# A change to a kernel

A Trainium2 kernel in raw Bass. Each change is traced through the code before it is run; then its result is given, and at the end why.

## The inputs

From the reference program:

~~~python
kernel_name = 'mk_metaformer_d1_conv_nchw128_r2_27ddea'
_drawn_inputs = setup_inputs
def setup_inputs(seed: int=0):
    np.random.seed(seed)
    _w = jnp.asarray
    def _rec_inputs():
        import jax
        import jax.numpy as jnp
        _gk = jax.random.key(seed)
        x = -7.109e-05 + 0.9999 * jax.random.normal(jax.random.fold_in(_gk, 1), (8, 64, 128, 128), jnp.float32)
        return x
    x = _rec_inputs()
    def _L0_conv_setup():
        import jax, jax.numpy as jnp
        import numpy as np
        C = 64
        GROUPS = 8
        EPS = 1e-05
        key = jax.random.key(seed)
        ks = jax.random.split(key, 7)
        x = jax.random.normal(ks[0], (8, C, 128, 128), dtype=jnp.float32)
        gn_w = jax.random.normal(ks[1], (C,), dtype=jnp.float32) * 0.02 + 1.0
        gn_b = jax.random.normal(ks[2], (C,), dtype=jnp.float32) * 0.02
        w1 = jax.random.normal(ks[3], (C, C), dtype=jnp.float32) * (1.0 / np.sqrt(C))
        b1 = jax.random.normal(ks[4], (C,), dtype=jnp.float32) * 0.02
        w2 = jax.random.normal(ks[5], (C, C), dtype=jnp.float32) * (1.0 / np.sqrt(C))
        b2 = jax.random.normal(ks[6], (C,), dtype=jnp.float32) * 0.02
        return {'x': x, 'gn_w': gn_w, 'gn_b': gn_b, 'w1': w1, 'b1': b1, 'w2': w2, 'b2': b2}
    _L0_conv_all = _L0_conv_setup()
    _L0_conv_in = {k: v for k, v in _L0_conv_all.items() if k in ('gn_w', 'gn_b', 'w1', 'b1', 'w2', 'b2')}
    del _L0_conv_all
    def _L0_ffn_setup():
        import jax, jax.numpy as jnp
        import numpy as np
        B, S, D, E, H, O, K = (256, 1024, 64, 32, 256, 64, 8)
        key = jax.random.key(seed)
        k0, k1, k2, k3 = jax.random.split(key, 4)
        x = jax.random.normal(k0, (B, S, D), dtype=jnp.float32)
        gate_w = jax.random.normal(k1, (E, D), dtype=jnp.float32) * (1.0 / np.sqrt(D))
        gate_b = jnp.zeros((E,), dtype=jnp.float32)
        weight1 = jax.random.uniform(k2, (E, D + 1, H), dtype=jnp.float32, minval=-1.0, maxval=1.0) * (1.0 / np.sqrt(D + 1))
        weight2 = jax.random.uniform(k3, (E, H + 1, O), dtype=jnp.float32, minval=-1.0, maxval=1.0) * (1.0 / np.sqrt(H + 1))
        return {'x': x, 'gate_w': gate_w, 'gate_b': gate_b, 'weight1': weight1, 'weight2': weight2}
    _L0_ffn_all = _L0_ffn_setup()
    _L0_ffn_in = {k: v for k, v in _L0_ffn_all.items() if k in ('gate_w', 'gate_b', 'weight1', 'weight2')}
    del _L0_ffn_all
    return {'x': x, 'L0_conv_gn_w': _L0_conv_in['gn_w'], 'L0_conv_gn_b': _L0_conv_in['gn_b'], 'L0_conv_w1': _L0_conv_in['w1'], 'L0_conv_b1': _L0_conv_in['b1'], 'L0_conv_w2': _L0_conv_in['w2'], 'L0_conv_b2': _L0_conv_in['b2'], 'L0_ffn_gate_w': _L0_ffn_in['gate_w'], 'L0_ffn_gate_b': _L0_ffn_in['gate_b'], 'L0_ffn_weight1': _L0_ffn_in['weight1'], 'L0_ffn_weight2': _L0_ffn_in['weight2']}
def setup_inputs(seed=0):
    import zlib
    import numpy as np
    out = dict(_drawn_inputs(seed))
    spreads = {'L0_ffn_gate_b': (0.0, 0.8)}
    factors = {'L0_conv_gn_w': 7.238,
     'L0_conv_gn_b': 8.0,
     'L0_conv_b1': 21.524,
     'L0_conv_b2': 5.331,
     'L0_ffn_gate_w': 8.0,
     'L0_ffn_weight1': 8.0,
     'L0_ffn_weight2': 8.0}
    for name, (base, spread) in spreads.items():
        noise = np.random.default_rng([zlib.crc32(name.encode()), seed]).standard_normal(out[name].shape)
        drawn = base * np.exp(spread * noise) if base else spread * noise
        out[name] = jnp.asarray(drawn.astype(out[name].dtype))
    for name, factor in factors.items():
        out[name] = (out[name] * factor).astype(out[name].dtype)
    return out
~~~

## The kernel

This version passes the check below. Parts that the changes do not touch are left out, as marked.

~~~python
from contextlib import ExitStack
import concourse.bass as bass
from concourse import mybir
F32 = mybir.dt.float32
F32R = mybir.dt.float32r
U32 = mybir.dt.uint32
ALU = mybir.AluOpType
ACT = mybir.ActivationFunctionType
AX = mybir.AxisListType
P = 128
C = 64
HALVES = 2
NB = 8
PIX = 128 * 128
HW = PIX // HALVES
CH = 512
SUB = 256
UN = 2 * CH
NU = HW // UN
NG = NU // 2
NE = 32
K = 8
HID = 256
EPS_C = 1e-6
EPS = 1e-5
GN_GROUP = 8
GATHERS = K * NE // P
PASSES = ((0, 6), (6, 8))
ADDS = ((0, 3), (3, 6), (6, 7), (7, 8))
SCATTERS = tuple((b, g) for b0 in (0, 3) for g in range(2) for b in range(b0, b0 + 3)) + ((6, 0), (7, 0), (6, 1), (7, 1))
PIECES = 4
PIECE = HW // 2 // PIECES
RING = 6
CAND = PIECES * K
MRG = 2 * CAND + PIECES
SQC = 3
C_JOBS = {(0, 0): 0, (0, 1): 1, (0, 2): 2, (1, 0): 3, (2, 0): 4, (2, 1): 5, (2, 2): 6, (3, 0): 7}
S_JOBS = {(4, 0): 0, (4, 1): 1, (4, 2): 2, (5, 0): 3, (5, 1): 4, (5, 2): 5, (6, 0): 6, (6, 1): 7}
L_JOBS = {(1, 1): 0, (1, 2): 1, (3, 1): 2, (3, 2): 3}
E_JOBS = {(7, 1): 0, (7, 2): 1}
M_JOB = (7, 0)
L_UNITS = (0, 1, 4, 5)
VALUES_AT = {1: 0, 2: 1, 3: 2, 4: 3}
PLACES_AT = {2: 0, 3: 1, 4: 2, 5: 3}
EXPLOG_AT = {3: 0, 4: 1, 5: 2, 6: 3}
LATE_ADDS = (6, 7)
DIAGS_AT, PAIR_AT, NORM_AT = (1, 2, 3), (2, 4, 5), (4, 5, 6)
def jobs_of(it):
    p1, tl = it + 1 < NB, 1 <= it <= NB
    jobs = {}
    if p1:
        jobs.update({at: ("C", k) for at, k in C_JOBS.items()})
        jobs.update({at: ("S", k) for at, k in S_JOBS.items()})
    if tl:
        jobs[M_JOB] = ("M", it - 1)
        if it < NB:
            jobs.update({at: ("L", k) for at, k in L_JOBS.items()})
    if it == NB - 1:
        jobs.update({at: ("E", k) for at, k in E_JOBS.items()})
    if it == NB:
        jobs.update({(0, k): ("E", k) for k in (2, 3)})
    return jobs
def job_count(it, kind, k):
    before = sum(len(jobs_of(i)) for i in range(-1, it))
    order = [jobs_of(it)[at] for at in sorted(jobs_of(it))]
    return before + order.index((kind, k)) + 1
def scaled(t, k):
    if t < NB - 1:
        return job_count(t + 1, "L", k)
    return job_count(NB - 1 + k // 2, "E", k)
def mean_count(n, k):
    return k // 2 + 1 if n == 0 else NG + 2 * (n - 1) + k // 4 + 1
def mk_metaformer_kernel(nc, x, gn_w, gn_b, w1T, b1, w2T, b2, gateT, gate_b, e_w1, e_w2, e_b2, *outs):
    ctx = ExitStack()
    with ctx:
        def sb(name, shape, dt=F32):
            return ctx.enter_context(nc.sbuf_tensor(name, shape, dt))
        def banks(name, n=1):
            return ctx.enter_context(nc.psum_tensor(name, [P, n * CH], F32))
        def sem(name):
            return ctx.enter_context(nc.semaphore(name))
        xs = [sb(f"xs{i}", [P, HW]) for i in range(2)]
        us = [sb(f"us{i}", [P, HW]) for i in range(2)]
        lg = sb("lg", [P, RING * PIECE])
        hid = sb("hid", [P, UN])
        tok = [sb(f"tok{i}", [P, HALVES, 8, C]) for i in range(2)]
        sqc = sb("sqc", [P, SQC * UN])
        sqx = sb("sqx", [P, 2 * UN])
        junk = sb("junk", [P, UN], mybir.dt.bfloat16)
        ident = sb("ident", [P, P])
        stat_w = sb("stat_w", [P, 8, 32])
        spread = sb("spread", [P, 16 * 64], F32R)
        second = sb("second", [P, 1])
        gsel = sb("gsel", [P, P])
        w1bd = sb("w1bd", [P, P])
        w1n = [sb(f"w1n{i}", [P, P]) for i in range(2)]
        cen = w1n[1]
        w2bd = sb("w2bd", [P, P])
        gbd = sb("gbd", [P, C])
        gcen = sb("gcen", [P, C])
# ... lines 101 to 105 left out
        rowoff = sb("rowoff", [P, 1])
        hi = sb("hi", [P, SUB], F32R)
        mean_s = sb("mean_s", [P, SUB], F32R)
        rstd_s = sb("rstd_s", [P, SUB], F32R)
        rstd2_s = sb("rstd2_s", [P, SUB], F32R)
        lnv, y0, ta, tb = (sb(n, [P, SUB]) for n in ("lnv", "y0", "ta", "tb"))
# ... lines 112 to 123 left out
        top_i = sb("top_i", [P, CAND], U32)
        top_hi = sb("top_hi", [P, CAND], U32)
# ... lines 126 to 141 left out
        def batches(ap):
            return ap.rearrange("p (b g c) -> p b g c", b=NB, g=GATHERS)
        rows_all = batches(sqc[:, 0:NB * GATHERS * C])
        zs = batches(sqc[:, 2 * CH:2 * CH + NB * GATHERS * C])
        ones = gsel
        ew1 = us[0][0:C + 1, :].rearrange("d (e n) -> d e n", e=NE)
        ew2 = xs[0][:, 0:NE * 2 * C].rearrange("p (e k o) -> p e k o", e=NE, k=2)
        eb2 = gbd[0:NE, :]
        eq = xs[0][:, HW // 2:HW].rearrange("p (b f i) -> p b f i", b=NB, f=GATHERS)
        late = lg[:, 2 * PIECE:4 * PIECE]
        pool_f = late[0:C + 1, 0:NE * NB + 3 * NB]
        zsq = [eq[:, 6:8].rearrange("p b f i -> p (b f i)"), late[:, CH:2 * CH]]
        diags = [eq[:, 7 - p % 2].rearrange("p f i -> p (f i)") for p in range(3)] + [late[:, 2 * CH:3 * CH]]
        hg = us[1][:, 0:4 * CH]
        ht = us[1][:, 4 * CH:5 * CH]
        eot = us[1][:, 5 * CH:7 * CH]
        zc = us[1][:, 7 * CH:9 * CH].rearrange("p (b g c) -> p b g c", b=NB, g=GATHERS)
        id2 = gcen
        eb2t = w1n[0][:, 0:NE]
        bc, cv = banks("bc", 2), banks("cv", 2)
        tl, st1, st2 = banks("tl", 2), banks("st1"), banks("st2")
        lgp, pt = tl[:, 0:CH], tl[:, CH:2 * CH]
        first_banks = [bc, cv]
        bc_of = [bc[:, 0:CH], bc[:, CH:2 * CH]]
        pc, pd = cv[:, 0:CH], cv[:, CH:2 * CH]
        gn_p = bc[:, 0:2]
        gnb_p = bc[:, 2:3]
        mrg_p = bc[:, CH:CH + 4 * MRG]
        h_banks, add_banks = (st1[:], pt, pd, pc), (st1[:], pc)
        w_in, x_in = sem("w_in"), [sem(f"x_in{m}") for m in range(NG)]
        const_p, const_v, const_d, const_t = sem("const_p"), sem("const_v"), sem("const_d"), sem("const_t")
        sumx_done, mean_ready, mean_steps = sem("sumx_done"), sem("mean_ready"), sem("mean_steps")
        bc_filled, bc_used = sem("bc_filled"), sem("bc_used")
        sqc_done, sumsq_done = sem("sqc_done"), sem("sumsq_done")
# ... lines 176 to 180 left out
        e_done, lcopy_done, t_done, tok_done = (sem(n) for n in ("e_done", "lcopy_done", "t_done", "tok_done"))
# ... lines 182 to 196 left out
        pxr_done, eq_ready, z_done, add_done, row_ready = (
            sem(n) for n in ("pxr_done", "eq_ready", "z_done", "add_done", "row_ready"))
        pex_done, ebias_ready = sem("pex_done"), sem("ebias_ready")
        pool_steps, const_steps = sem("pool_steps"), sem("const_steps")
        x_h = x.rearrange("b c (h m n) -> b h c m n", h=HALVES, m=NG)
        out_ts = [o.rearrange("(h u p t) c -> u p h (t c)", h=HALVES, u=NU, p=P) for o in outs]
        RSTD_STEPS, GN_STEPS, LN2_STEPS, TOP_STEPS, MRG_STEPS = 4, 7, 5, 11, 11
        def unit(buf, u, ring=NU):
            j = u % ring
            return buf[:, UN * j:UN * (j + 1)]
        def half_chunk(buf, u, h, sl):
            return buf[C * h:C * h + C, UN * u + CH * sl:UN * u + CH * sl + CH]
        bc_l = bc[:].rearrange("p (sl i r) -> p i sl r", sl=2, i=2)
        def place(b, i):
            return PIECE * ((PIECES * b + i) % RING)
        def piece(b, i):
            return lg[:, place(b, i):place(b, i) + PIECE]
        def used(eng, it, kind, k):
            eng.wait_ge(bc_used, job_count(it, kind, k))
        def wait(eng, s, value):
            if value > 0:
                eng.wait_ge(s, value)
        class Steps:
            def __init__(self, eng, s, base):
                self.eng, self.sem, self.base, self.n = eng, s, base, 0
            def __call__(self, ins):
                self.n += 1
                ins.then_inc(self.sem, 1)
                self.eng.wait_ge(self.sem, self.base + self.n)
        def newton(link, v, y, a, eps):
            link(nc.vector.scalar_tensor_tensor(out=a, in0=v, scalar=eps, in1=y, op0=ALU.add, op1=ALU.mult))
            link(nc.vector.scalar_tensor_tensor(out=a, in0=a, scalar=-0.5, in1=y, op0=ALU.mult, op1=ALU.mult))
# ... lines 229 to 231 left out
            def load(b, m, slot):
                for h in range(HALVES):
                    sp.dma_start(xs[slot][C * h:C * h + C, 2 * UN * m:2 * UN * (m + 1)], x_h[b, h, :, m, :]).then_inc(x_in[m], 16)
# ... lines 235 to 250 left out
            def load_weights(part):
                e = slice(NE // 8 * part, NE // 8 * (part + 1))
                if part == 0:
                    sp.wait_ge(grp_done, 7 * NG)
                    sp.dma_start(eb2, e_b2).then_inc(ew_in, 16)
                sp.dma_start(ew1[:, e], e_w1[:, e]).then_inc(ew_in, 16)
                sp.dma_start(ew2[:, e], e_w2[:, e]).then_inc(ew_in, 16)
            def store(b, u):
                sp.wait_ge(tok_done, NU * b + u + 1)
                sp.dma_start(out_ts[b][u], tok[u % 2][:].rearrange("p h t c -> p h (t c)")).then_inc(stored[u % 2], 16)
# ... lines 261 to 278 left out
        def _(pe):
            def sum_group(dst, src, m, ring, first):
                for sub in range(2):
                    for w in range(2):
                        for sl in range(2):
                            c, q, col = 2 * w + sl, 2 * m + sub, UN * ((2 * m + w) % ring) + CH * sl + SUB * sub
                            mm = pe.matmul(dst[32 * c:32 * c + 32], stat_w[:, q, :], src[:, col:col + SUB],
                                           start=first and m == 0 and sub == 0, stop=True, skip_group_check=True)
                return mm
            def conv1(b, par, u):
                if u == 0:
                    pe.wait_ge(w1n_ready, 2 * b + 1)
                wait(pe, x1_done, NU * b + u)
                for h, sl in ((0, 0), (1, 1), (0, 1), (1, 0)):
                    r = slice(C * h, C * h + C)
                    mm = pe.matmul(cv[C * sl:C * sl + C, CH * h:CH * h + CH], w1n[par][r, r], half_chunk(us[par], u, h, sl),
                                   start=True, stop=True)
                mm.then_inc(c_done, 1)
            def conv2(b, u):
                pe.wait_ge(h_done, NU * b + u + 1)
                for sl, h in ((0, 0), (1, 1), (0, 1), (1, 0)):
                    r = slice(C * sl, C * sl + C)
                    mm = pe.matmul(cv[C * h:C * h + C, CH * sl:CH * sl + CH], w2bd[r, r], hid[r, CH * h:CH * h + CH],
                                   start=True, stop=True)
                mm.then_inc(d_done, 1)
            def tokens(b, par, u):
                pe.wait_ge(x1_done, NU * b + u + 1)
                wait(pe, tok_done, NU * b + u)
                wait(pe, lcopy_done, NU * b + u)
                for k in range(8):
                    mm = pe.transpose(tl[:, P * k:P * k + P], unit(xs[par], u)[:, k:UN:8], ident[:])
                mm.then_inc(t_done, 1)
            def logits(b, par, u):
                pe.wait_ge(tok_done, NU * b + u + 1)
                for sl in range(2):
                    for sub in range(2):
                        for h in range(2):
                            c, col = 2 * sub + h, UN * u + CH * sl + SUB * sub
                            mm = pe.matmul(lgp[NE * c:NE * c + NE, SUB * sl:SUB * sl + SUB], gcen[:, NE * h:NE * h + NE],
                                           xs[par][:, col:col + SUB], start=True, stop=True)
                mm.then_inc(e_done, 1)
            def x1_sums(b, par, m):
                if m == 0:
                    wait(pe, var2_ready, b)
                if m == 2 and b == NB - 1:
                    pe.wait_ge(var2_ready, NB)
                pe.wait_ge(x1_done, NU * b + 2 * m + 2)
                sum_group(st2[:, 0:SUB], xs[par], m, NU, True)
            def x1_square_sums(b, m):
                pe.wait_ge(sqx_done, NU * b + 2 * m + 2)
                sum_group(st2[:, SUB:2 * SUB], sqx, m, 2, False).then_inc(grp_done, 1)
            def x_sums(n, m):
                if m == 0:
                    wait(pe, rstd_ready, n)
                pe.wait_ge(x_in[m], 32 * (n + 1))
                mm = sum_group(st1[:, 0:SUB], xs[n % 2], m, NU, True)
                if m % 2 == 1:
                    mm.then_inc(sumx_done, 1)
            def first_x_sums(m):
                pe.wait_ge(x_in[m], 32)
                wait(pe, mean_ready, m)
                sum_group(st2[:, 0:SUB], xs[0], m, NU, True).then_inc(sumx_done, 1)
            def xc_square_sums(n, m):
                pe.wait_ge(sqc_done, NU * n + 2 * m + 2)
                sum_group(st1[:, SUB:2 * SUB], sqc, m, SQC, n == 0).then_inc(sumsq_done, 1)
            def spread_at(it, at):
                if at in jobs_of(it):
                    spread_stat(it, *jobs_of(it)[at])
            def spread_stat(it, kind, k):
                n, t, out = it + 1, it - 1, bc
                if kind == "L" and k == 0:
                    pe.wait_ge(rstd2_ready, t + 1)
                if kind == "L" and k == 2 and it == NB - 1:
                    pe.wait_ge(eq_ready, 1)
                if kind == "E":
                    pe.wait_ge(rstd2_ready, NB + k // 2)
                if kind == "C":
                    pe.wait_ge(mean_ready, mean_count(n, k))
                    if n == 0:
                        pe.wait_ge(const_v, 2)
                if kind == "S" and k == 0:
                    pe.wait_ge(rstd_ready, n + 1)
                if it >= 0 and (kind, k) == jobs_of(it)[min(jobs_of(it))]:
                    pe.wait_ge(w1n_ready, 2 * min(it + 1, NB))
                if it < 0:
                    out = first_banks[k % 2]
                    wait(pe, bc_used, job_count(it, kind, k) - 2)
                else:
                    wait(pe, bc_used, job_count(it, kind, k) - 1)
                if kind == "M":
                    pe.wait_ge(cnd4_ready, k + 1)
                    if it == NB - 1:
                        pe.wait_ge(eq_ready, 3)
                    pe.matmul(mrg_p, fold[:].rearrange("p g e -> p (g e)"), cnd4[:].rearrange("p r c -> p (r c)"),
                              start=True, stop=True).then_inc(bc_filled, 1)
                    return
                for i in range(2):
                    for sl in range(2):
                        if kind in ("L", "E"):
                            u = L_UNITS[k] + 2 * i
                            c, w = 2 * (u % 2) + sl, 4 * C * (u // 2)
                            weights, stat = spread[32 * c:32 * c + 32, w:w + 4 * C:2], rstd2_s
                        else:
                            c, w = 2 * (k % 2) + sl, 2 * C * (2 * (k // 2) + i)
                            weights, stat = spread[32 * c:32 * c + 32, w:w + 2 * C], mean_s if kind == "C" else rstd_s
                        mm = pe.matmul(out[:, CH * sl + SUB * i:CH * sl + SUB * i + SUB], weights,
                                       stat[32 * c:32 * c + 32, :], start=True, stop=True)
                mm.then_inc(bc_filled, 1)
            def norm_sums(n):
                pe.wait_ge(gnred_ready, 2 * (n + 1))
                if n == 0:
                    pe.wait_ge(const_p, 2)
                    pe.wait_ge(w_in, 16 * 18)
                pe.matmul(gn_p, gsel[:], gs[:], start=True, stop=True).then_inc(gnps_done, 1)
            def norm_bias(n):
                pe.wait_ge(gnbias_ready, n + 1)
                pe.matmul(gnb_p, w1bd[:], gt[:, 7:8], start=True, stop=True).then_inc(gnps_done, 1)
            def step(it, s):
                par, n = it % 2, it + 1
# ... lines 398 to 457 left out
            def pool_rows(b0, b1):
                for b in range(b0, b1):
                    for g in range(GATHERS):
                        mm = pe.matmul(pc[0:C, NE * b:NE * b + NE], zs[:, b, g, :], esel[:],
                                       start=(g == 0), stop=(g == GATHERS - 1))
                mm.then_inc(pool_done, 1)
            def spread_pixels(p):
                pe.wait_ge(diag_ready, p + 1)
                pe.wait_ge(bc_used, job_count(7, "L", 1) if p == 0 else job_count(7, "L", 3) if p < 3 else job_count(8, "M", 7))
                wait(pe, eq_ready, p - 1)
                pe.matmul(bc_of[p % 2], ones[:], diags[p], start=True, stop=True).then_inc(pxr_done, 1)
            pe.wait_ge(const_v, 1)
            prologue()
# ... lines 471 to 474 left out
            def experts_in(p):
                pe.wait_ge(z_ready, p + 1)
                if p == 0:
                    pe.wait_ge(x1_done, NU * NB)
                pool_rows(*PASSES[p])
            def experts_up(p):
                pe.wait_ge(pooled_ready, p + 1)
                if p == 0:
                    pe.wait_ge(ebias_ready, 1)
                    pe.wait_ge(tok_done, NU * NB)
                else:
                    pe.wait_ge(row_ready, 2)
                for e in range(NE):
                    grp, slot = e // 4, e % 4
                    mm = pe.matmul(h_banks[grp // 2][32 * slot:32 * slot + 32, HID * (grp % 2):HID * (grp % 2) + HID],
                                   pool_f[:, NB * e:NB * e + 32], ew1[:, e, :], start=True, stop=True, skip_group_check=True)
                    if e % 8 == 7:
                        mm.then_inc(l1_done, 1)
            def experts_turn(p):
                for i in range(4):
                    pe.wait_ge(gelu_done, 4 * p + i + 1)
                    for k in range(4):
                        mm = pe.transpose(h_banks[i][:, P * k:P * k + P], hg[:, CH * i + P * k:CH * i + P * k + P], ident[:])
                    mm.then_inc(t2_done, 1)
            def experts_down(p):
                pe.wait_ge(ht_ready, 4 * p + 4)
                for e in range(0, NE, 2):
                    for k in range(2):
                        for par in range(2):
                            col = 32 * (2 * (e // 4) + k) + NB * ((e + par) % 4)
                            mm = pe.matmul(pd[C * par:C * par + C, NB * (e // 2):NB * (e // 2) + NB], ew2[:, e + par, k, :],
                                           ht[:, col:col + NB], start=(k == 0), stop=(k == 1), skip_group_check=True)
                mm.then_inc(l2_done, 1)
            def expert_rows(p):
                b0, b1 = PASSES[p]
                pe.wait_ge(eo_ready, p + 1)
                for b in range(b0, b1):
                    mm = pe.matmul(pt[:, C * (b - b0):C * (b - b0) + C], eot[:, P * b:P * b + P], id2[:], start=True, stop=True)
                mm.then_inc(ob_done, 1)
            def add_rows(p):
                pe.wait_ge(z_done, p + 1)
                pe.wait_ge(eq_ready, 3 + p)
                for i in (2 * p, 2 * p + 1):
                    for b in range(*ADDS[i]):
                        for g in range(GATHERS):
                            col = GATHERS * C * (b - ADDS[i][0]) + C * g
                            for f in range(GATHERS):
                                mm = pe.matmul(add_banks[i % 2][:, col:col + C], eq[:, b, f, P * g:P * g + P], zc[:, b, f, :],
                                               start=(f == 0), stop=(f == GATHERS - 1))
                    mm.then_inc(add_done, 1)
# ... lines 525 to 549 left out
        def _(act):
            def rsqrt_start(v, ln, y, eps, ln_done, y_ready, count):
                nc.scalar.activation(ln, v, ACT.Ln, bias=eps).then_inc(ln_done, 1)
                act.wait_ge(ln_done, count)
                nc.scalar.activation(y, ln, ACT.Exp, scale=-0.5).then_inc(y_ready, 1)
            def token_rsqrt(part, b0, b1):
                act.wait_ge(rvar_ready, part + 1)
                n = slice(GATHERS * b0, GATHERS * b1)
                rsqrt_start(tr[:, 1, n], tr[:, 3, n], tr[:, 2, n], 0.0, rln_done, ry_ready, part + 1)
            def relu(b, par, u):
                act.wait_ge(c_done, NU * b + u + 1)
                wait(act, d_done, NU * b + u)
                if u == 0:
                    act.wait_ge(w1n_ready, 2 * (b + 1))
                nc.scalar.activation(hid[:], cv[:], ACT.Relu, bias=b1n[:, par:par + 1]).then_inc(h_done, 1)
            def token_copy(b, u):
                act.wait_ge(t_done, NU * b + u + 1)
                wait(act, stored[u % 2], 16 * ((NU * b + u) // 2))
                nc.scalar.activation(tok[u % 2][:].rearrange("p h t c -> p t h c"),
                                     tl[:].rearrange("p (t h c) -> p t h c", t=8, h=2), ACT.Copy).then_inc(tok_done, 1)
            def logits_copy(b, u):
                act.wait_ge(e_done, NU * b + u + 1)
                i = PIECES * b + u // 2
                if i >= RING:
                    act.wait_ge(expl_done, i - RING + 1)
                col = place(b, u // 2) + CH * (u % 2)
                nc.scalar.activation(lg[:, col:col + CH], lgp, ACT.Copy).then_inc(lcopy_done, 1)
            def square_x1(b, par, u):
                act.wait_ge(x1_done, NU * b + u + 1)
                wait(act, grp_done, NG * b + u // 2)
                nc.scalar.activation(unit(sqx, u, 2), unit(xs[par], u), ACT.Square).then_inc(sqx_done, 1)
            def square_at(it, at):
                if at in jobs_of(it):
                    square_stat(it, *jobs_of(it)[at])
            def square_stat(it, kind, k):
                n = it + 1
                if kind == "C":
                    used(act, it, kind, k)
                    wait(act, sumsq_done, NG * n + (k - 1) // 2 if k >= SQC else NG * n)
                    nc.scalar.activation(unit(sqc, k, SQC), unit(us[n % 2], k), ACT.Square).then_inc(sqc_done, 1)
                if kind == "S":
                    used(act, it, kind, k)
# ... lines 592 to 596 left out
            def explog(t, i):
                act.wait_ge(top_ready, PIECES * t + i + 1)
                nc.scalar.activation(piece(t, i), piece(t, i), ACT.Exp, bias=nmax[:, i:i + 1],
                                     accum_out=cnd[:, 2 * CAND + i:2 * CAND + i + 1]).then_inc(expl_done, 1)
            def ln2_mean_square(f):
                act.wait_ge(grp_done, NG * (f + 1) if f < NB - 1 else NG * (NB - 1) + 2 * (f - NB + 2))
                nc.scalar.activation(ta[:], st2[:, 0:SUB], ACT.Square).then_inc(msq_done, 1)
            def ln2_rsqrt(t):
                act.wait_ge(var2_ready, t + 1)
                rsqrt_start(v2[:], ta[:], y2[:], 0.0, ln2_done, y2_ready, t + 1)
            def merge_exps(m):
                act.wait_ge(bias_ready, m + 1)
                nc.scalar.activation(tval[:], pick[:, 0:GATHERS], ACT.Exp, bias=gbm[:, 1:2]).then_inc(tval_done, 1)
                nc.scalar.activation(dexp[:], cval[:, 0:4 * CAND:K].rearrange("p (r i) -> p r i", r=4), ACT.Exp,
                                     bias=gbm[:, 1:2]).then_inc(tval_done, 1)
            def ln1_rsqrt(n):
                act.wait_ge(sumsq_done, NG * (n + 1))
                if n == 0:
                    act.wait_ge(const_v, 2)
                nc.scalar.activation(lnv[:], st1[:, SUB:2 * SUB], ACT.Ln, bias=gt[:, 10:11]).then_inc(lnv_done, 1)
                act.wait_ge(lnv_done, n + 1)
                nc.scalar.activation(y0[:], lnv[:], ACT.Exp, scale=-0.5).then_inc(y0_ready, 1)
            def norm_rsqrt(n):
                act.wait_ge(gnv_ready, n + 1)
                rsqrt_start(gt[:, 3:4], gt[:, 8:9], gt[:, 4:5], 0.0, gnln_done, gny_ready, n + 1)
# ... lines 622 to 674 left out
            def gelu(p):
                nc.scalar.preload_act_table_set("gelu_and_others")
                for i in range(4):
                    act.wait_ge(l1_done, 4 * p + i + 1)
                    nc.scalar.activation(hg[:, CH * i:CH * i + CH], h_banks[i], ACT.Gelu).then_inc(gelu_done, 1)
# ... lines 680 to 687 left out
        def _(dve):
            def use_at(it, at):
                if at in jobs_of(it):
                    use_spread(it, *jobs_of(it)[at])
            def use_spread(it, kind, k):
                n, t = it + 1, it - 1
                stat = first_banks[k % 2] if it < 0 else bc
                dve.wait_ge(bc_filled, job_count(it, kind, k))
                if kind == "M":
                    m4 = mrg_p.rearrange("p (r c) -> p r c", r=4)
                    nc.vector.tensor_copy(cval[:].rearrange("p (r k) -> p r k", r=4), m4[:, :, 0:CAND])
                    ins = nc.vector.tensor_copy(mrg[:], m4[:, :, CAND:])
                elif kind in ("L", "E"):
                    u = L_UNITS[k]
                    if kind == "E":
                        t = NB - 1
                    dve.wait_ge(lcopy_done, NU * t + u + 3)
                    lt = lg[:, place(t, u // 2):place(t, u // 2) + 2 * PIECE]
                    lt = lt.rearrange("p (i w sl r) -> p w i sl r", i=2, w=2, sl=2)[:, u % 2]
                    ins = nc.vector.tensor_tensor(lt, lt, bc_l, ALU.mult)
                elif kind == "C":
                    ins = nc.vector.tensor_tensor(unit(us[n % 2], k), unit(xs[n % 2], k), stat[:], ALU.subtract)
                else:
                    ins = nc.vector.tensor_tensor_reduce(unit(us[n % 2], k), unit(us[n % 2], k), stat[:], 1.0, 0.0,
                                                         ALU.mult, ALU.add, gsum[:, k:k + 1])
                ins.then_inc(bc_used, 1)
            def x1(b, par, u):
                dve.wait_ge(d_done, NU * b + u + 1)
                dve.wait_ge(s_done, NU * b + u + 1)
                xu = unit(xs[par], u)
                nc.vector.scalar_tensor_tensor(out=xu, in0=cv[:], scalar=vecs[:, 3:4], in1=xu,
                                               op0=ALU.add, op1=ALU.add).then_inc(x1_done, 1)
            def mean(n, k):
                stat, count = st2 if n == 0 else st1, mean_count(n, k)
                link = Steps(dve, mean_steps, count - 1)
                dve.wait_ge(sumx_done, count)
                link(nc.vector.tensor_copy(hi[:], stat[:, 0:SUB]))
                if k > 0:
                    used(dve, n - 1, "C", k - 1)
                nc.vector.scalar_tensor_tensor(out=mean_s[:], in0=hi[:].bitcast(F32), scalar=second[:], in1=stat[:, 0:SUB],
                                               op0=ALU.mult, op1=ALU.add).then_inc(mean_ready, 1)
            def rstd(n):
                link = Steps(dve, rstd_steps, RSTD_STEPS * n)
                dve.wait_ge(y0_ready, n + 1)
                newton(link, st1[:, SUB:2 * SUB], y0[:], tb[:], EPS_C)
                link(nc.vector.scalar_tensor_tensor(out=tb[:], in0=tb[:], scalar=1.5, in1=y0[:], op0=ALU.add, op1=ALU.mult))
                link(nc.vector.tensor_copy(hi[:], tb[:]))
                nc.vector.scalar_tensor_tensor(out=rstd_s[:], in0=hi[:].bitcast(F32), scalar=second[:], in1=tb[:],
                                               op0=ALU.mult, op1=ALU.add).then_inc(rstd_ready, 1)
            def norm_reduce(n):
                used(dve, n - 1, "S", NU - 1)
                nc.vector.tensor_reduce(gs[:, 0:1], gsum[:], AX.X, ALU.add).then_inc(gnred_ready, 1)
                dve.wait_ge(usq_done, NU * (n + 1))
                nc.vector.tensor_reduce(gs[:, 1:2], gsq[:], AX.X, ALU.add).then_inc(gnred_ready, 1)
            gns = Steps(dve, gn_steps, 0)
            def norm_variance(n):
                link = gns
                dve.wait_ge(gnps_done, 2 * n + 1)
                link(nc.vector.tensor_copy(gt[:, 0:2], gn_p))
                link(nc.vector.scalar_tensor_tensor(out=gt[:, 2:3], in0=gt[:, 0:1], scalar=gt[:, 0:1], in1=gt[:, 1:2],
                                                    op0=ALU.mult, op1=ALU.subtract))
                link(nc.vector.tensor_scalar(gt[:, 2:3], gt[:, 2:3], -1.0, EPS, ALU.mult, ALU.add))
                nc.vector.tensor_scalar(gt[:, 3:4], gt[:, 2:3], EPS, None, ALU.max).then_inc(gnv_ready, 1)
# ... lines 751 to 761 left out
            def norm_bias(n):
                nxt = n % 2
                dve.wait_ge(gnps_done, 2 * n + 2)
                nc.vector.tensor_tensor(b1n[:, nxt:nxt + 1], vecs[:, 2:3], gnb_p, ALU.subtract).then_inc(w1n_ready, 1)
            ln2 = Steps(dve, ln2_steps, 0)
            def ln2_variance(f):
                link = ln2
                dve.wait_ge(msq_done, f + 1)
                var = st2[:, SUB:2 * SUB] if f < NB - 1 else v2[:]
                link(nc.vector.scalar_tensor_tensor(out=var, in0=st2[:, SUB:2 * SUB], scalar=EPS, in1=ta[:],
                                                    op0=ALU.add, op1=ALU.subtract))
                nc.vector.tensor_scalar(v2[:], var, EPS, None, ALU.max).then_inc(var2_ready, 1)
            def ln2_rstd(f):
                link = ln2
                dve.wait_ge(y2_ready, f + 1)
                newton(link, v2[:], y2[:], tb[:], 0.0)
                link(nc.vector.scalar_tensor_tensor(out=tb[:], in0=tb[:], scalar=1.5, in1=y2[:], op0=ALU.add, op1=ALU.mult))
                link(nc.vector.tensor_copy(hi[:], tb[:]))
                nc.vector.scalar_tensor_tensor(out=rstd2_s[:], in0=hi[:].bitcast(F32), scalar=second[:], in1=tb[:],
                                               op0=ALU.mult, op1=ALU.add).then_inc(rstd2_ready, 1)
                assert link.n == LN2_STEPS * (f + 1), link.n
            def top_values(t, i):
                link = Steps(dve, top_steps, TOP_STEPS * t + 2 * i)
                for k in range(2 * (i // 2), 2 * (i // 2) + 2):
                    dve.wait_ge(bc_used, scaled(t, k))
                link(nc.vector.max(cnd[:, K * i:K * i + K], piece(t, i)))
            def top_places(t, i):
                link = Steps(dve, top_steps, TOP_STEPS * t + 2 * i + 1)
                link(nc.vector.max_index(top_i[:, K * i:K * i + K], cnd[:, K * i:K * i + K], piece(t, i)))
                nc.vector.tensor_scalar(nmax[:, i:i + 1], cnd[:, K * i:K * i + 1], -1.0, None, ALU.mult).then_inc(top_ready, 1)
            def candidates(t):
                link = Steps(dve, top_steps, TOP_STEPS * t + 2 * PIECES)
                pix = cnd[:, CAND:2 * CAND]
                link(nc.vector.tensor_scalar(top_hi[:], top_i[:], 0xFFFFFF00, None, ALU.bitwise_and))
                link(nc.vector.scalar_tensor_tensor(out=pix, in0=top_i[:], scalar=rowoff[:], in1=top_hi[:],
                                                    op0=ALU.add, op1=ALU.add))
                link(nc.vector.tensor_tensor(pix, pix, pixbase[:], ALU.add))
                assert link.n + 2 * PIECES == TOP_STEPS, link.n
                dve.wait_ge(expl_done, PIECES * (t + 1))
                nc.vector.tensor_tensor(cnd4[:], cnd[:].unsqueeze(1).broadcast_to([P, 4, MRG]),
                                        kmask[:].unsqueeze(2).broadcast_to([P, 4, MRG]), ALU.mult).then_inc(cnd4_ready, 1)
            def merge_pixels(it, m):
                link = Steps(dve, mrg_steps, MRG_STEPS * m)
# ... lines 805 to 822 left out
            def merge_values(m, link):
                dve.wait_ge(tval_done, 2 * (m + 1))
                link(nc.vector.tensor_tensor(djunk[:], dexp[:], mrg[:, :, CAND:], ALU.mult))
                link(nc.vector.tensor_reduce(gbm[:, 2:3], djunk[:].rearrange("p r k -> p (r k)"), AX.X, ALU.add))
                link(nc.vector.reciprocal(gbm[:, 3:4], gbm[:, 2:3]))
                nc.vector.tensor_scalar(tv_all[:, m, :], tval[:], gbm[:, 3:4], None, ALU.mult).then_inc(idx_ready, 1)
                assert link.n == MRG_STEPS, link.n
# ... lines 830 to 878 left out
            def token_norm(part, b0, b1, stages=(0, 1, 2)):
# ... lines 880 to 894 left out
                if 2 in stages:
# ... lines 896 to 898 left out
                    lns(nc.vector.tensor_tensor(ws, rs, tv_all[:, b0:b1].rearrange("p b g -> p (b g)"), ALU.mult))
                    nc.vector.tensor_tensor(zz, zz, ws.unsqueeze(2).broadcast_to(shape), ALU.mult).then_inc(z_ready, 1)
            def diagonals(p):
                dve.wait_ge(idx_ready, 2 * p + 2)
                pairs = px_all[:, 2 * p:2 * p + 2, :].rearrange("p b g -> p (b g)")
                shape = [P, 2 * GATHERS, P]
                nc.vector.tensor_tensor(diags[p].rearrange("p (n i) -> p n i", i=P), ident[:].unsqueeze(1).broadcast_to(shape),
                                        pairs.unsqueeze(2).broadcast_to(shape), ALU.mult).then_inc(diag_ready, 1)
            def equal_pixels(p):
                dve.wait_ge(pxr_done, p + 1)
                for i, b in enumerate((2 * p, 2 * p + 1)):
                    for f in range(GATHERS):
                        ins = nc.vector.tensor_scalar(eq[:, b, f, :], bc_of[p % 2][:, SUB * i:SUB * i + SUB],
                                                      px_all[:, b, f:f + 1], None, ALU.is_equal)
                ins.then_inc(eq_ready, 1)
                dve.wait_ge(eq_ready, p + 1)
            cs = Steps(dve, const_steps, 0)
            nc.vector.memset(w1bd[:], 0.0)
            nc.vector.memset(w2bd[:], 0.0)
            nc.vector.memset(gbd[:], 0.0).then_inc(const_d, 1)
            for r in range(4):
                nc.vector.memset(rowoff[32 * r:32 * r + 32, :], float(SUB * (r // 2) + HW * (r % 2)))
            nc.vector.memset(gt[:, 10:11], EPS_C)
            cs(nc.vector.memset(stat_w[:], 0.0))
            sw = stat_w[:].rearrange("p q m -> p (q m)")
            for h in range(HALVES):
                for d in range(2):
                    ins = nc.vector.memset(sw[C * h:C * h + C, h + 16 * d:h + 16 * d + 34 * 7 + 1:34], 1.0 / C)
            ins.then_inc(const_v, 1)
            dve.wait_ge(const_p, 1)
            for q in range(4):
                r = slice(32 * q, 32 * q + 32)
                lo, up = (ident[r, 32 * q + 16 * i:32 * q + 16 * (i + 1)] for i in range(2))
                nc.vector.tensor_tensor(tb[r, 0:16], lo, up, ALU.add)
                cs(nc.vector.tensor_reduce(tb[r, 16:17], up, AX.X, ALU.add))
            nc.vector.tensor_copy(spread[:].rearrange("p (r y) -> p r y", y=C), tb[:, 0:16].unsqueeze(2).broadcast_to([P, 16, C]))
            nc.vector.tensor_scalar(second[:], tb[:, 16:17], -1.0, None, ALU.mult)
            nc.vector.tensor_reduce(kmask[:], ident[:].rearrange("p (k e) -> p k e", k=4), AX.X, ALU.add)
            cs(nc.vector.tensor_reduce(esel[:], ident[:].rearrange("p (k e) -> p e k", k=4), AX.X, ALU.add))
            nc.vector.tensor_copy(fold[:], esel[:].unsqueeze(1).broadcast_to([P, 4, NE]))
            for i in range(PIECES):
                nc.vector.memset(pixbase[:, K * i:K * i + K], float(2 * PIECE * i))
            cs(nc.vector.memset(cen[:], 0.0))
# ... lines 942 to 950 left out
            dve.wait_ge(const_t, 1)
            nc.vector.tensor_copy(gcen[:], lgp[:, 0:C]).then_inc(const_v, 1)
            rstd(0)
            for k in range(NU):
# ... lines 955 to 963 left out
            def pooled(p):
                b0, b1 = PASSES[p]
                dve.wait_ge(pool_done, p + 1)
                if p == 0:
                    dve.wait_ge(zero_ready, 1)
                else:
                    dve.wait_ge(l1_done, 4)
                nc.vector.tensor_copy(pool_f[0:C, 0:NE * NB].rearrange("c (e b) -> c b e", b=NB)[:, b0:b1],
                                      pc[0:C, 0:NE * NB].rearrange("c (b e) -> c b e", b=NB)[:, b0:b1]).then_inc(pooled_ready, 1)
            def turned(p):
                for i in range(4):
                    dve.wait_ge(t2_done, 4 * p + i + 1)
                    nc.vector.tensor_copy(ht[:, P * i:P * i + P].rearrange("p (a b) -> p a b", b=NB),
                                          h_banks[i].rearrange("p (a r) -> p a r", r=32)[:, :, 0:NB]).then_inc(ht_ready, 1)
# ... lines 978 to 988 left out
            def contributions(p):
                b0, b1 = PASSES[p]
                dve.wait_ge(ob_done, p + 1)
                shape = [P, b1 - b0, GATHERS, C]
                nc.vector.tensor_tensor(zc[:, b0:b1],
                                        pt[:, 0:C * (b1 - b0)].rearrange("p (b c) -> p b c", c=C).unsqueeze(2).broadcast_to(shape),
                                        tv_all[:, b0:b1].unsqueeze(3).broadcast_to(shape), ALU.mult).then_inc(z_done, 1)
            def result_rows(i):
                b0, b1 = ADDS[i]
                dve.wait_ge(add_done, i + 1)
                rv = rows_all[:, b0:b1].rearrange("p b g c -> p (b g c)")
                nc.vector.tensor_tensor(rv, rv, add_banks[i % 2][:, 0:GATHERS * C * (b1 - b0)], ALU.add).then_inc(row_ready, 1)
# ... lines 1001 to 1052 left out
            def gather(b):
                for q in range(2):
                    pool.wait_ge(stored[q], 16 * (NU // 2) * (b + 1))
                pool.wait_ge(idx_out, b + 1)
                for g in range(GATHERS):
                    nc.gpsimd.indirect_dma_start(
                        rows_all[:, b, g, :], None, outs[b],
                        bass.IndirectOffsetOnAxis(ap=idx_all[:, b, g:g + 1], axis=0)).then_inc(rows_in[b >= 6], 16)
            def add(n, k):
                used(pool, n - 1, "S", k)
                if n == 0 and k == 0:
                    pool.wait_ge(w1n_ready, 2)
                if k in LATE_ADDS:
                    pool.wait_ge(x1_done, NU * n + 2)
                xu, su = unit(xs[n % 2], k), unit(us[n % 2], k)
                nc.gpsimd.tensor_tensor(xu, xu, su, ALU.add).then_inc(s_done, 1)
# ... lines 1069 to 1091 left out
def kernel(x, L0_conv_gn_w, L0_conv_gn_b, L0_conv_w1, L0_conv_b1, L0_conv_w2, L0_conv_b2,
# ... lines 1093 to 1097 left out
    ins = {
        "x": np.ascontiguousarray(x).reshape(NB, C, PIX),
        "gn_w": L0_conv_gn_w, "gn_b": L0_conv_gn_b,
        "w1T": np.asarray(L0_conv_w1).T, "b1": L0_conv_b1,
        "w2T": np.asarray(L0_conv_w2).T, "b2": L0_conv_b2,
        "gateT": np.asarray(L0_ffn_gate_w).T, "gate_b": L0_ffn_gate_b,
# ... lines 1104 to 1108 left out
    for name, a in ins.items():
        a = np.ascontiguousarray(a)
        arrays[f"in_{name}"] = a
        args.append(nc.dram_tensor(f"in_{name}", a.shape, mybir.dt.from_np(a.dtype), kind="ExternalInput").ap())
    names = [f"out_rows{b}" for b in range(NB)]
    for name in names:
        args.append(nc.dram_tensor(name, (PIX, C), F32, kind="ExternalOutput").ap())
# ... lines 1116 to 1120 left out
~~~

## The check

Each version is built for the chip and then run in the instruction-level simulator with its race detector on. The run must end, and the outputs must be finite and agree with the reference within bounds. A version can fail by a data race, a semaphore race, a deadlock, NaN or inf, wrong values, a read of memory that it has not written, or a refusal by the build. The simulator fills memory that was never written with NaN and refuses most reads of bytes that still belong to an earlier tile.

## Change 1, to the kernel above

~~~diff
--- before.py
+++ after.py
@@ -30,7 +30,7 @@
 SCATTERS = tuple((b, g) for b0 in (0, 3) for g in range(2) for b in range(b0, b0 + 3)) + ((6, 0), (7, 0), (6, 1), (7, 1))
 PIECES = 4
 PIECE = HW // 2 // PIECES
-RING = 6
+RING = 5
 CAND = PIECES * K
 MRG = 2 * CAND + PIECES
 SQC = 3
@@ -39,7 +39,6 @@
 L_JOBS = {(1, 1): 0, (1, 2): 1, (3, 1): 2, (3, 2): 3}
 E_JOBS = {(7, 1): 0, (7, 2): 1}
 M_JOB = (7, 0)
-L_UNITS = (0, 1, 4, 5)
 VALUES_AT = {1: 0, 2: 1, 3: 2, 4: 3}
 PLACES_AT = {2: 0, 3: 1, 4: 2, 5: 3}
 EXPLOG_AT = {3: 0, 4: 1, 5: 2, 6: 3}
@@ -90,6 +89,7 @@
         ident = sb("ident", [P, P])
         stat_w = sb("stat_w", [P, 8, 32])
         spread = sb("spread", [P, 16 * 64], F32R)
+        spread2 = sb("spread2", [P, PIECES * 2 * P], F32R)
         second = sb("second", [P, 1])
         gsel = sb("gsel", [P, P])
         w1bd = sb("w1bd", [P, P])
@@ -148,10 +148,10 @@
         ew2 = xs[0][:, 0:NE * 2 * C].rearrange("p (e k o) -> p e k o", e=NE, k=2)
         eb2 = gbd[0:NE, :]
         eq = xs[0][:, HW // 2:HW].rearrange("p (b f i) -> p b f i", b=NB, f=GATHERS)
-        late = lg[:, 2 * PIECE:4 * PIECE]
+        late = lg[:, 2 * PIECE:3 * PIECE]
         pool_f = late[0:C + 1, 0:NE * NB + 3 * NB]
-        zsq = [eq[:, 6:8].rearrange("p b f i -> p (b f i)"), late[:, CH:2 * CH]]
-        diags = [eq[:, 7 - p % 2].rearrange("p f i -> p (f i)") for p in range(3)] + [late[:, 2 * CH:3 * CH]]
+        zsq = [eq[:, 6:8].rearrange("p b f i -> p (b f i)"), sqx[:, 0:CH]]
+        diags = [eq[:, 7 - p % 2].rearrange("p f i -> p (f i)") for p in range(3)] + [late[:, CH:2 * CH]]
         hg = us[1][:, 0:4 * CH]
         ht = us[1][:, 4 * CH:5 * CH]
         eot = us[1][:, 5 * CH:7 * CH]
@@ -161,6 +161,7 @@
         bc, cv = banks("bc", 2), banks("cv", 2)
         tl, st1, st2 = banks("tl", 2), banks("st1"), banks("st2")
         lgp, pt = tl[:, 0:CH], tl[:, CH:2 * CH]
+        lg_banks = (lgp, pt)
         first_banks = [bc, cv]
         bc_of = [bc[:, 0:CH], bc[:, CH:2 * CH]]
         pc, pd = cv[:, 0:CH], cv[:, CH:2 * CH]
@@ -200,13 +201,12 @@
         pool_steps, const_steps = sem("pool_steps"), sem("const_steps")
         x_h = x.rearrange("b c (h m n) -> b h c m n", h=HALVES, m=NG)
         out_ts = [o.rearrange("(h u p t) c -> u p h (t c)", h=HALVES, u=NU, p=P) for o in outs]
-        RSTD_STEPS, GN_STEPS, LN2_STEPS, TOP_STEPS, MRG_STEPS = 4, 7, 5, 11, 11
+        RSTD_STEPS, GN_STEPS, LN2_STEPS, TOP_STEPS, MRG_STEPS = 4, 7, 5, 13, 11
         def unit(buf, u, ring=NU):
             j = u % ring
             return buf[:, UN * j:UN * (j + 1)]
         def half_chunk(buf, u, h, sl):
             return buf[C * h:C * h + C, UN * u + CH * sl:UN * u + CH * sl + CH]
-        bc_l = bc[:].rearrange("p (sl i r) -> p i sl r", sl=2, i=2)
         def place(b, i):
             return PIECE * ((PIECES * b + i) % RING)
         def piece(b, i):
@@ -313,9 +313,9 @@
                 for sl in range(2):
                     for sub in range(2):
                         for h in range(2):
-                            c, col = 2 * sub + h, UN * u + CH * sl + SUB * sub
-                            mm = pe.matmul(lgp[NE * c:NE * c + NE, SUB * sl:SUB * sl + SUB], gcen[:, NE * h:NE * h + NE],
-                                           xs[par][:, col:col + SUB], start=True, stop=True)
+                            c, col, r = 2 * sl + sub, UN * u + CH * sl + SUB * sub, slice(C * h, C * h + C)
+                            mm = pe.matmul(lg_banks[h][NE * c:NE * c + NE, 0:SUB], gcen[r, NE * h:NE * h + NE],
+                                           xs[par][r, col:col + SUB], start=True, stop=True)
                 mm.then_inc(e_done, 1)
             def x1_sums(b, par, m):
                 if m == 0:
@@ -372,15 +372,18 @@
                     pe.matmul(mrg_p, fold[:].rearrange("p g e -> p (g e)"), cnd4[:].rearrange("p r c -> p (r c)"),
                               start=True, stop=True).then_inc(bc_filled, 1)
                     return
+                if kind in ("L", "E"):
+                    for h in range(2):
+                        for w in range(2):
+                            r, col = slice(C * w, C * w + C), P * (2 * k + h)
+                            mm = pe.matmul(bc[:, CH * w + SUB * h:CH * w + SUB * h + SUB], spread2[r, col:col + P], rstd2_s[r, :],
+                                           start=True, stop=True)
+                    mm.then_inc(bc_filled, 1)
+                    return
                 for i in range(2):
                     for sl in range(2):
-                        if kind in ("L", "E"):
-                            u = L_UNITS[k] + 2 * i
-                            c, w = 2 * (u % 2) + sl, 4 * C * (u // 2)
-                            weights, stat = spread[32 * c:32 * c + 32, w:w + 4 * C:2], rstd2_s
-                        else:
-                            c, w = 2 * (k % 2) + sl, 2 * C * (2 * (k // 2) + i)
-                            weights, stat = spread[32 * c:32 * c + 32, w:w + 2 * C], mean_s if kind == "C" else rstd_s
+                        c, w = 2 * (k % 2) + sl, 2 * C * (2 * (k // 2) + i)
+                        weights, stat = spread[32 * c:32 * c + 32, w:w + 2 * C], mean_s if kind == "C" else rstd_s
                         mm = pe.matmul(out[:, CH * sl + SUB * i:CH * sl + SUB * i + SUB], weights,
                                        stat[32 * c:32 * c + 32, :], start=True, stop=True)
                 mm.then_inc(bc_filled, 1)
@@ -481,7 +484,7 @@
                 pe.wait_ge(pooled_ready, p + 1)
                 if p == 0:
                     pe.wait_ge(ebias_ready, 1)
-                    pe.wait_ge(tok_done, NU * NB)
+                    pe.wait_ge(lcopy_done, NU * NB)
                 else:
                     pe.wait_ge(row_ready, 2)
                 for e in range(NE):
@@ -573,7 +576,8 @@
                 if i >= RING:
                     act.wait_ge(expl_done, i - RING + 1)
                 col = place(b, u // 2) + CH * (u % 2)
-                nc.scalar.activation(lg[:, col:col + CH], lgp, ACT.Copy).then_inc(lcopy_done, 1)
+                nc.scalar.activation(lg[:, col:col + CH].rearrange("p (h r) -> p h r", h=2),
+                                     tl[:].rearrange("p (h r) -> p h r", h=2)[:, :, 0:SUB], ACT.Copy).then_inc(lcopy_done, 1)
             def square_x1(b, par, u):
                 act.wait_ge(x1_done, NU * b + u + 1)
                 wait(act, grp_done, NG * b + u // 2)
@@ -698,13 +702,10 @@
                     nc.vector.tensor_copy(cval[:].rearrange("p (r k) -> p r k", r=4), m4[:, :, 0:CAND])
                     ins = nc.vector.tensor_copy(mrg[:], m4[:, :, CAND:])
                 elif kind in ("L", "E"):
-                    u = L_UNITS[k]
                     if kind == "E":
                         t = NB - 1
-                    dve.wait_ge(lcopy_done, NU * t + u + 3)
-                    lt = lg[:, place(t, u // 2):place(t, u // 2) + 2 * PIECE]
-                    lt = lt.rearrange("p (i w sl r) -> p w i sl r", i=2, w=2, sl=2)[:, u % 2]
-                    ins = nc.vector.tensor_tensor(lt, lt, bc_l, ALU.mult)
+                    dve.wait_ge(lcopy_done, NU * t + 2 * k + 2)
+                    ins = nc.vector.tensor_tensor(piece(t, k), piece(t, k), bc[:], ALU.mult)
                 elif kind == "C":
                     ins = nc.vector.tensor_tensor(unit(us[n % 2], k), unit(xs[n % 2], k), stat[:], ALU.subtract)
                 else:
@@ -782,8 +783,7 @@
                 assert link.n == LN2_STEPS * (f + 1), link.n
             def top_values(t, i):
                 link = Steps(dve, top_steps, TOP_STEPS * t + 2 * i)
-                for k in range(2 * (i // 2), 2 * (i // 2) + 2):
-                    dve.wait_ge(bc_used, scaled(t, k))
+                dve.wait_ge(bc_used, scaled(t, i))
                 link(nc.vector.max(cnd[:, K * i:K * i + K], piece(t, i)))
             def top_places(t, i):
                 link = Steps(dve, top_steps, TOP_STEPS * t + 2 * i + 1)
@@ -792,9 +792,12 @@
             def candidates(t):
                 link = Steps(dve, top_steps, TOP_STEPS * t + 2 * PIECES)
                 pix = cnd[:, CAND:2 * CAND]
-                link(nc.vector.tensor_scalar(top_hi[:], top_i[:], 0xFFFFFF00, None, ALU.bitwise_and))
+                link(nc.vector.tensor_scalar(top_hi[:], top_i[:], 0xFFFFFE00, None, ALU.bitwise_and))
                 link(nc.vector.scalar_tensor_tensor(out=pix, in0=top_i[:], scalar=rowoff[:], in1=top_hi[:],
                                                     op0=ALU.add, op1=ALU.add))
+                link(nc.vector.tensor_scalar(top_hi[:], top_i[:], SUB, None, ALU.bitwise_and))
+                link(nc.vector.scalar_tensor_tensor(out=pix, in0=top_hi[:], scalar=float(HW // SUB - 1), in1=pix,
+                                                    op0=ALU.mult, op1=ALU.add))
                 link(nc.vector.tensor_tensor(pix, pix, pixbase[:], ALU.add))
                 assert link.n + 2 * PIECES == TOP_STEPS, link.n
                 dve.wait_ge(expl_done, PIECES * (t + 1))
@@ -917,7 +920,7 @@
             nc.vector.memset(w2bd[:], 0.0)
             nc.vector.memset(gbd[:], 0.0).then_inc(const_d, 1)
             for r in range(4):
-                nc.vector.memset(rowoff[32 * r:32 * r + 32, :], float(SUB * (r // 2) + HW * (r % 2)))
+                nc.vector.memset(rowoff[32 * r:32 * r + 32, :], float(SUB * r))
             nc.vector.memset(gt[:, 10:11], EPS_C)
             cs(nc.vector.memset(stat_w[:], 0.0))
             sw = stat_w[:].rearrange("p q m -> p (q m)")
@@ -932,6 +935,13 @@
                 nc.vector.tensor_tensor(tb[r, 0:16], lo, up, ALU.add)
                 cs(nc.vector.tensor_reduce(tb[r, 16:17], up, AX.X, ALU.add))
             nc.vector.tensor_copy(spread[:].rearrange("p (r y) -> p r y", y=C), tb[:, 0:16].unsqueeze(2).broadcast_to([P, 16, C]))
+            for q in range(4):
+                r = slice(32 * q, 32 * q + 32)
+                for k in range(PIECES):
+                    both = spread2[r, 2 * P * k:2 * P * (k + 1)].rearrange("p (h sl b e) -> p sl h b e", h=2, sl=2, b=2)
+                    picked = tb[r, 4 * k:4 * k + 4].rearrange("p (b h) -> p h b", b=2).unsqueeze(3).broadcast_to([32, 2, 2, NE])
+                    nc.vector.tensor_copy(both[:, q % 2], picked)
+                    nc.vector.tensor_scalar(both[:, 1 - q % 2], picked, 0.0, None, ALU.mult)
             nc.vector.tensor_scalar(second[:], tb[:, 16:17], -1.0, None, ALU.mult)
             nc.vector.tensor_reduce(kmask[:], ident[:].rearrange("p (k e) -> p k e", k=4), AX.X, ALU.add)
             cs(nc.vector.tensor_reduce(esel[:], ident[:].rearrange("p (k e) -> p e k", k=4), AX.X, ALU.add))
~~~

### Trace

1. The diff in order.
 - `RING` goes from 6 to 5, so `lg` has 5 slots; `L_UNITS` and `bc_l` are removed.
 - `spread2` is added, [128, 1024] F32R.
 - `late` becomes slot 2 only; `zsq[1]` moves to `sqx[:, 0:CH]`; `diags[3]` moves to `late[:, CH:2 * CH]`.
 - `lg_banks = (lgp, pt)` is added, and `TOP_STEPS` becomes 13.
 - `logits` uses K=64 and two banks; the "L"/"E" spread uses `spread2` with K=64.
 - `experts_up` waits on `lcopy_done`; `logits_copy` reads both `tl` banks.
 - `use_spread` multiplies one piece; `top_values` waits for one job; `candidates` gets two more instructions; `rowoff` changes.
 - A fill loop for `spread2` is added.

2. Space. PIECE is 8192/2/4 = 1024. `lg` falls from 6144 to 5120 fp32, which is -4096 bytes per partition. `spread2` is 4\*2\*128 = 1024 fp32, which is +4096 bytes. The net change is 0.

3. Logits banks. Do two row tiles meet in one PSUM bank? `h` picks rows 0-63 or 64-127 (`gcen[r, ...]`, `xs[par][r, ...]`), and `lg_banks[h]` picks bank 0 or 1 of `tl`. Row tile 0 writes only `lgp` and row tile 64 only `pt`; c = 2\*sl+sub gives output partitions 0, 32, 64, 96. The Trainium skill (PSUM) warns of different row tiles in one bank, and this mapping avoids that. Both operands start at the same partition, 64h. Each matmul has `start=True` on its own quadrant and bank, so nothing accumulates there.

4. Ownership of `pt`. `logits` waits for `tok_done` >= NU\*b+u+1, so the token copy has read both banks. `tokens` of the next unit waits for `lcopy_done` NU\*b+u, so the logits have been copied out before both banks are overwritten. `experts_up` writes `h_banks[1]`, which is `pt`; its wait is now `lcopy_done` >= 64, which follows the last logits copy. Closed.

5. The copy. Source `tl` as (h r) with r=512, cut to 0:256, gives [128,2,256]; the destination is 512 columns as (h r). A piece is therefore laid out as [w, h, r] of 2, 2, 256, with w = u%2, and its row is 32\*(2sl+sub)+e.

6. The spread. The output column is 512w+256h, the same as the piece, so `bc[:]` (1024) matches `piece(t, k)` (1024) element for element. Row tile 64w writes bank w only. Do the weights pick the right statistic? `stat_w` puts the mean of (q=2m+sub, h) at row h+2q = 4m+2sub+h of chunk 32c, c=2w+sl, with a second copy 16 higher. `picked` is `tb[r, 4k:4k+4]` as (b h), so index 4k+2b+h, where b is sub and k is the piece. `both` is (h sl b e); column block h of 128 holds output rows 64sl+32b+e. Partition group q gets `picked` at sl=q%2 and zero at the other sl. Group q=2w+sl lies in rows 64w..64w+63. Example: k=1, w=1, h=0, sl=1, sub=1 picks row 4+2=6 of group 3, which is m=1, sub=1, h=0. Correct.

7. Could a zero weight meet NaN? `rstd2_s` is written on all 128 partitions, and `ln2_variance` clamps with EPS, so rows not yet summed for batch 7 (m=2,3 at f=7) remain finite. E jobs 0,1 need pieces 0,1 and wait `rstd2_ready` 8; jobs 2,3 wait 9, which matches the two halves.

8. Fill of `spread2`. `picked` is [32,2,2,32] with a zero step in e, and `both[:, q % 2]` is [32,2,2,32]. Every byte is written: 2 values of sl by 128 columns, for 4 k and 4 q. The reads of `tb` follow the `cs` wait on each q's reduce, which is later in the FIFO than the add. The later `cs` wait on `esel` covers the fills before `rstd(0)` reuses `tb`. PE first reads `spread2` after `rstd2_ready`, a later DVE increment. Ordered.

9. DVE counts. `use_spread` waits `lcopy_done` 8t+2k+2: 2, 4, 6, 8 against formerly 3, 4, 7, 8, never stricter, and exactly the two units of piece k. `top_values(t,i)` needs piece i only, and waits `scaled(t, i)`. `top_steps`: 2 per piece gives 8, and `candidates` links 5, so 13 agrees with the assert.

10. Pixels. `top_i` = 512w+256h+r. The mask `0xFFFFFE00` gives 512w; the sum with `rowoff` is 1024w+256h+r+256(2sl+sub). Then `top_i & 256` = 256h, times 31, adds 7936h, so h contributes 8192h = HW\*h. `pixbase` adds 2048i. The result is the pixel number. Each instruction is linked, so the reuse of `top_hi` is safe, and the values stay below 2^24.

11. Ring. Piece 4b+i waits `expl_done` 4b+i-4. Piece 4b waits for all of batch b-2. Pieces 4b+1, 4b+2, 4b+3 wait for `explog(b-1, 0)`, `(b-1, 1)`, `(b-1, 2)`, set at steps 3, 4, 5. Since ACT is one FIFO, could `logits_copy(b, 2)` be queued ahead of `explog(b-1, 0)`? That would be a deadlock. The deciding lines are in `step`, left out. A unit's logits come after conv1, ReLU, conv2, x1, transposes and the token copy, so unit 2 plausibly comes at step 3 or later; no printed line contradicts this. It stays open. Slots are otherwise safe: the wait covers the previous owner's last access, the Exp in place, and DVE's searches precede it through `top_ready`.

12. Late buffers. Batch 7's pieces 28..31 take slots 3, 4, 0, 1, so slot 2 last held piece 27, batch 6's last. `diagonals(3)` waits `idx_ready` 8, long after `expl_done` 28 was waited for in `candidates(6)`. `pool_f` (280 columns) and `diags[3]` (512..1023) are disjoint. The fill of `pool_f` formerly sat over piece 26, now over 27; its wait is left out, so whether it demands 28 is not shown. DVE's `pooled` waits for `zero_ready`.

13. `zsq[1]` in `sqx`: part 1 needs 2\*2\*64 = 256 columns of 512. Does it overtake the last square sums? The gather of batch 7 needs `idx_out` 8, hence the merge, E jobs 2,3, `rstd2_ready` 9 and `grp_done` 32. Those sums are the last read of `sqx`. The exact waits in `token_norm` are left out, but the row data it reads come from that gather.

14. Weighing. No printed line produces a fault: layouts, pixel arithmetic, counts and banks agree. The riskiest new access is the shorter `lg` ring, closed for data by `act.wait_ge(expl_done, i - RING + 1)`; a deadlock through the unseen step order, then a race on the `pool_f` fill over slot 2, are the remaining doubts. The forecast is a pass.

Verdict before the run: it passes the check (chance of passing: 77 in 100).

### Result

The version passed the check.

## Why change 1 passed

A near version failed with a data race:

~~~text
PsumBankConflict: PSUM bank conflict (core 0): PE WRITE(bc) and the earlier PE WRITE(bc) both use PSUM bank 0, partitions 0-31, and nothing orders them: the earlier instruction is PE instruction #9 and engine PE is only synchronized with PE instructions through #8. PSUM collision: two Tensor Engine matmuls from different row tiles (stationary operands at SBUF partitions 0 and 64, tiling mode 32x128) write the same PSUM bank quadrant (partitions 0-127 and 0-127) without ordering. The PE array runs different row tiles of one tiling mode concurrently; on trn2 this is NRT error 1004 (PSUM_COLLISION) at 4 or more fp32 columns per matmul and silently wrong sums at 1-2 columns.
[cut]
~~~

From that version to this one (the hunks that bear on the fault; 13 others are left out):

~~~diff
--- before.py
+++ after.py
@@ -285,12 +286,4 @@
                                            start=first and m == 0 and sub == 0, stop=True, skip_group_check=True)
                 return mm
-            def sum_quarters(dst, src, m, ring, first):
-                for w in range(2):
-                    for sub in range(2):
-                        for sl in range(2):
-                            c, q, col = 2 * sub + sl, 2 * m + w, UN * ((2 * m + w) % ring) + CH * sl + SUB * sub
-                            mm = pe.matmul(dst[32 * c:32 * c + 32], stat_w[:, q, :], src[:, col:col + SUB],
-                                           start=first and m == 0 and w == 0, stop=True, skip_group_check=True)
-                return mm
             def conv1(b, par, u):
                 if u == 0:
@@ -339,5 +332,5 @@
                     wait(pe, rstd_ready, n)
                 pe.wait_ge(x_in[m], 32 * (n + 1))
-                mm = sum_quarters(st1[:, 0:SUB], xs[n % 2], m, NU, True)
+                mm = sum_group(st1[:, 0:SUB], xs[n % 2], m, NU, True)
                 if m % 2 == 1:
                     mm.then_inc(sumx_done, 1)
@@ -345,8 +338,8 @@
                 pe.wait_ge(x_in[m], 32)
                 wait(pe, mean_ready, m)
-                sum_quarters(st2[:, 0:SUB], xs[0], m, NU, True).then_inc(sumx_done, 1)
+                sum_group(st2[:, 0:SUB], xs[0], m, NU, True).then_inc(sumx_done, 1)
             def xc_square_sums(n, m):
                 pe.wait_ge(sqc_done, NU * n + 2 * m + 2)
-                sum_quarters(st1[:, SUB:2 * SUB], sqc, m, SQC, n == 0).then_inc(sumsq_done, 1)
+                sum_group(st1[:, SUB:2 * SUB], sqc, m, SQC, n == 0).then_inc(sumsq_done, 1)
             def spread_at(it, at):
                 if at in jobs_of(it):
@@ -380,13 +373,16 @@
                               start=True, stop=True).then_inc(bc_filled, 1)
                     return
+                if kind in ("L", "E"):
+                    for h in range(2):
+                        for w in range(2):
+                            r, col = slice(C * w, C * w + C), P * (2 * k + h)
+                            mm = pe.matmul(bc[:, CH * w + SUB * h:CH * w + SUB * h + SUB], spread2[r, col:col + P], rstd2_s[r, :],
+                                           start=True, stop=True)
+                    mm.then_inc(bc_filled, 1)
+                    return
                 for i in range(2):
                     for sl in range(2):
-                        c = 2 * i + sl
-                        if kind in ("L", "E"):
-                            w = 4 * C * k
-                            weights, stat = spread[32 * c:32 * c + 32, w:w + 4 * C:2], rstd2_s
-                        else:
-                            w = 2 * C * k
-                            weights, stat = spread[32 * c:32 * c + 32, w:w + 2 * C], mean_s if kind == "C" else rstd_s
+                        c, w = 2 * (k % 2) + sl, 2 * C * (2 * (k // 2) + i)
+                        weights, stat = spread[32 * c:32 * c + 32, w:w + 2 * C], mean_s if kind == "C" else rstd_s
                         mm = pe.matmul(out[:, CH * sl + SUB * i:CH * sl + SUB * i + SUB], weights,
                                        stat[32 * c:32 * c + 32, :], start=True, stop=True)
~~~

The case turns on the rule in the message, which the Trainium skill's PSUM page also gives: TensorE matmuls from different row tiles of one tiling mode must not write one PSUM bank quadrant without ordering.

The near version broke it in `spread_stat`. With `c = 2 * i + sl`, `weights` at `spread[32 * c:32 * c + 32, ...]` and output column `CH * sl + SUB * i`, bank sl=0 of `bc` receives c=0 (partition 0) and then c=2 (partition 64). Nothing orders the two within one job. That matches "stationary operands at SBUF partitions 0 and 64, tiling mode 32x128". The first such job, "C" with k=0 in the prologue, is the likely pair.

Here the C and S jobs use `c, w = 2 * (k % 2) + sl, ...`, so both values of i share one row tile per bank; `bc_used` orders successive jobs that write the same banks. The underlying layout comes from `sum_group` (c = 2w + sl) instead of `sum_quarters`. The new L and E jobs pair row tile 64w with bank w through `bc[:, CH * w + SUB * h:...]`, and `logits` pairs row tile 64h with `lg_banks[h]`. The starting kernel was protected likewise: its c did not depend on i.

The trace in hindsight. Steps 3 and 6 decided it: each 64-row tile keeps to its own PSUM bank, in `logits` and in the L and E jobs. The unchanged C and S loop, where the near version failed, got no bank check of its own, though its c there does not depend on i. Step 11 guessed the order in `step`, step 12 left the wait of the `pool_f` fill open, and step 13 inferred the order in `token_norm`. The pass settles for this run that the five-slot ring does not deadlock and that no race was reported on slot 2 or `sqx`; it says nothing more about the chip.

To carry over. When a matmul loop changes which stationary partitions feed which output columns, list row tile against PSUM bank for every matmul of a job; two row tiles of one tiling mode in one bank quadrant need ordering between them.
